# A change to a kernel

A Trainium2 kernel in raw Bass. Each change is traced through the code before it is run; then its result is given, and at the end why.

## The inputs

From the reference program:

~~~python
kernel_name = 'mk_sandwich_d1_jaxref_r8_345f2d'
~~~

The reference program's inputs, by name, type and shape:

~~~text
L0_attn_x: float32 [4, 256, 256]
L0_attn_norm_w: float32 [256]
L0_attn_in_proj_w: float32 [1024, 256]
L0_attn_conv_w: float32 [512, 1, 4]
L0_attn_conv_b: float32 [512]
L0_attn_x_proj_w: float32 [33, 512]
L0_attn_dt_w: float32 [512, 1]
L0_attn_dt_b: float32 [512]
L0_attn_A_log: float32 [512, 16]
L0_attn_D_param: float32 [512]
L0_attn_out_proj_w: float32 [256, 512]
L0_ffn_router_weight: float32 [32, 256]
L0_ffn_e_bias: float32 [32]
L0_ffn_Wg: float32 [32, 176, 256]
L0_ffn_Wu: float32 [32, 176, 256]
L0_ffn_Wd: float32 [32, 256, 176]
L0_ffn_sWg: float32 [352, 256]
L0_ffn_sWu: float32 [352, 256]
L0_ffn_sWd: float32 [256, 352]
~~~

## The kernel

This version passes the check below. Parts that the changes do not touch are left out, as marked.

~~~python
import math
from contextlib import ExitStack
import concourse.bass as bass
import numpy as np
from concourse import mybir
ALU = mybir.AluOpType
ACT = mybir.ActivationFunctionType
AX = mybir.AxisListType
F32 = mybir.dt.float32
F32R = mybir.dt.float32r
BF16 = mybir.dt.bfloat16
F16 = mybir.dt.float16
I32 = mybir.dt.int32
P = 128
BATCH, SEQ, D = 4, 256, 256
TOK = BATCH * SEQ
NT = TOK // P
HALF = 512
NH = TOK // HALF
TPH = NT // NH
KD = D // P
DI = 512
NQ = DI // P
NS = 16
KC = 4
NX = 2 * NS + 1
EPS = 1e-5
E, I, SI = 32, 176, 352
NG, TKG, TOPK = 8, 4, 8
GE = E // NG
SCALE = 2.5
NBS = (SI + P - 1) // P
WB = 2 * KD * P + D
RING = 3
assert NBS == RING
LEAD = NH * NBS
HI = I // 2
GU = 2 * I
WE = KD * GU + 2 * D
HR = P // 2
HALVES = (TOK * TOPK + E * (HR - 1)) // HR
TILES = (HALVES + 1) // 2
SLOTS = TILES
# ... lines 44 to 50 stand in the diff
BOUNDED = "DVE takes the minimum with the last expert, and a sum of zeros and ones is not negative"
TILE_WORK = XG * ROW + 2 * KD * P + 4 * I + 4 * P + YB * D + 4 * SLOTS + YB
NOWHERE = 2.0 ** 20
# ... lines 54 to 65 stand in the diff
OFF_CB = OFF_CONV + NQ * KC
OFF_XP = OFF_CB + NQ
# ... lines 68 to 70 left out
OFF_DP = OFF_AL + NQ * NS
OFF_RW = OFF_DP + NQ
# ... lines 73 to 79 stand in the diff
            return ctx.enter_context(nc.sbuf_tensor(name, shape, dt))
        def sem(name):
            return ctx.enter_context(nc.semaphore(name))
        x_sb = sb("x_sb", [P, NT, D])
        x1 = sb("x1", [P, NT, D])
        par = sb("par", [P, NPAR])
        idn = sb("idn", [P, P])
        eb = sb("eb", [P, E])
        stats = sb("stats", [P, NT, 6])
        mv = sb("mv", [P, NT, 2])
# ... lines 90 to 98 stand in the diff
            def sbe(name, shape, dt=F32):
                return early.enter_context(nc.sbuf_tensor(name, shape, dt))
# ... lines 101 to 133 left out
        with ExitStack() as routing:
            def sbr(name, shape, dt=F32):
                return routing.enter_context(nc.sbuf_tensor(name, shape, dt))
# ... lines 137 to 139 left out
            xn2 = sbr("xn2", [P, NT, D])
            xfh = sbr("xfh", [P, KD, TOK], F32R)
            xfl = sbr("xfl", [P, KD, TOK], F32R)
            rwh = sbr("rwh", [P, KD, E], F32R)
            rwl = sbr("rwl", [P, KD, E], F32R)
            wh = sbr("wh", [P, RING, WB], F32R)
            wl = sbr("wl", [P, RING, WB], F32R)
            sg = sbr("sg", [P, 2, HALF])
# ... lines 148 to 161 stand in the diff
            ct = sbr("ct", [P, 8, E])
            pos8 = sbr("pos8", [P, NT * TOPK])
            hi8 = sbr("hi8", [P, NT * TOPK], F16)
            lo8 = sbr("lo8", [P, NT * TOPK], F16)
            ones = sbr("ones", [P, NT * E])
        sfc = rt[:, 9, :]
        scores = rt[:, 10, :]
# ... lines 169 to 185 left out
        ps = ctx.enter_context(nc.psum_tensor("ps", [P, 8, HALF], F32))
        def pair(k):
            return ps[:, 2 * k:2 * k + 2, :].rearrange("p a b -> p (a b)")
        rows_d = nc.dram_tensor("token_rows", [TOK, ROW], F32, kind="Internal").ap()
        y_d = nc.dram_tensor("expert_rows", [YROWS, D], F32, kind="Internal").ap()
        b_scratch = nc.dram_tensor("b_scratch", [NS, TOK], F32, kind="Internal").ap()
# ... lines 192 to 200 left out
        dve_step = sem("dve_step")
# ... lines 202 to 235 left out
        s_hc = sem("hc_ready")
# ... lines 237 to 243 stand in the diff
        s_var3 = sem("variance3_ready")
        s_xf = sem("xf_ready")
        s_tp2 = sem("xf_transposed")
        s_lg = sem("logits_done")
        s_sc = sem("scores_ready")
        s_cmb = sem("combine_ready")
        s_rwh = sem("router_weights_high_ready")
        s_rwl = sem("router_weights_low_ready")
        s_scT = sem("scores_transposed")
        s_xh = sem("xf_high_ready")
        s_xl = sem("xf_low_ready")
        s_g = sem("gate_done")
        s_u = sem("up_done")
        s_d = sem("down_done")
        s_sg = sem("silu_gate_ready")
        s_h = sem("h_ready")
        s_hh = sem("h_high_ready")
        s_hl = sem("h_low_ready")
# ... lines 262 to 269 stand in the diff
        s_dest = sem("destinations_ready")
        s_crow = sem("token_weights_stored")
        s_mask = sem("chosen_experts_ready")
        s_rank = sem("ranks_ready")
        s_oh = sem("one_hots_ready")
        s_ohi = sem("tile_one_hots_ready")
        s_hit = sem("token_one_hots_ready")
        s_ohm = sem("one_hots_summed")
# ... lines 278 to 283 left out
        s_rows = sem("token_rows_stored")
# ... lines 285 to 308 left out
        def _(sp):
# ... lines 310 to 336 left out
            sp.dma_start(csum[:], sums_d).then_inc(s_con, 16)
            sp.wait_ge(s_dbu, NS * NQ - 1)
            sp.wait_ge(s_scan, NS * NQ - 1)
            for b in range(RING):
                sp.dma_start(wraw[:, b, :], w_shared[b]).then_inc(s_wld[b], 16)
            def load_expert(e):
                sp.dma_start(wexp[:, e * WE:(e + 1) * WE], w_exp[e]).then_inc(s_wx[e // GROUP_E], 16)
            for e in range(EARLY_E):
                load_expert(e)
            sp.wait_ge(s_yz, NQ + 1)
            sp.wait_ge(s_o, NT)
# ... lines 348 to 363 stand in the diff
            sp.wait_ge(s_dn, TILES)
            yt = y_d.rearrange("(p t k) d -> p t k d", p=P, t=NT)
            for t in range(NT):
                sp.dma_start(yall[:, t, :, :], yt[:, t, :, :]).then_inc(s_fl[t], 16)
            ot = out.rearrange("b s d -> (b s) d").rearrange("(t p) d -> p t d", p=P)
            for c in range(NT // 2):
                sp.wait_ge(s_fin, 2 * c + 2)
                sp.dma_start(ot[:, 2 * c:2 * c + 2, :], x1[:, 2 * c:2 * c + 2, :]).then_inc(s_out, 16)
            sp.wait_ge(s_out, 16 * (NT // 2))
        @block.tensor
        def _(pe):
            def keep_warm(n, bank, moving, cols):
                for _ in range(n):
                    mm = nc.tensor.matmul(ps[:, bank, 0:cols], idn[:], moving, start=True, stop=True)
                return mm
# ... lines 379 to 450 left out
            for q in range(NQ):
                for k in range(4):
# ... lines 453 to 456 left out
                    if k == 1 and q:
                        pe.wait_ge(s_yz, q)
# ... lines 459 to 464 left out
                with pe.Fori(1, 4) as j:
                    for k in range(4):
                        c_bcast(4 * j + k, (s_hc, 4 * j + (NS * q + k)))
# ... lines 468 to 473 stand in the diff
                                          start=(q == 0), stop=(q == NQ - 1))
                return mm
            def y_add_half(h):
# ... lines 477 to 518 stand in the diff
                    mm = nc.tensor.transpose(ps[:, ROUTER_BANK, t * E:(t + 1) * E], scoresT[:, t * P:(t + 1) * P],
                                             idn[0:E, 0:E])
                mm.then_inc(s_scT, 1)
            def ranks():
                pe.wait_ge(s_mask, 1)
                pe.wait_ge(s_mz, 1)
                pe.wait_ge(s_scc, 1)
                pe.wait_ge(s_con, 32)
                nc.tensor.matmul(ps[:, ROUTER_BANK, 0:(NT + 1) * E], csum[:, 0, :], mask[:], start=True, stop=False,
                                 skip_group_check=True)
                for t in range(NT):
                    rest = mask[:, t * E:(t + 1) * E].rearrange("p (a e) -> p a e", a=1).to_broadcast([P, NT - t, E])
                    mm = nc.tensor.matmul(ps[:, ROUTER_BANK, (t + 1) * E:(NT + 1) * E].rearrange("p (a e) -> p a e", e=E),
                                          csum[:, 1, :], rest, start=False, stop=(t == NT - 1), skip_group_check=True)
                mm.then_inc(s_rank, 1)
# ... lines 534 to 541 stand in the diff
                        mm = nc.tensor.matmul(ps[:, ROUTER_BANK, first:first + SLOTS], lo[:, k, :], hi[:, k, :],
# ... lines 543 to 614 stand in the diff
                pe.wait_ge(s_gat[j % XG], 16 * (j // XG + 1))
# ... lines 616 to 642 left out
            def tile_down(j, at):
# ... lines 644 to 646 left out
                for k in range(2):
                    for h in range(2):
                        mm = nc.tensor.matmul(ps[h * HR:(h + 1) * HR, YBB[j % 2], 0:D],
                                              hT[0:HI, j % 2, k * P + h * HR:k * P + (h + 1) * HR],
                                              second[0:HI, j % WBUF, KD * GU + k * D:KD * GU + (k + 1) * D] if h else
                                              wexp[0:HI, bass.ds(at + (KD * GU + k * D), D)], start=(k == 0),
# ... lines 653 to 659 stand in the diff
                if j % 8 == 0:
# ... lines 661 to 683 left out
        def _(act):
# ... lines 685 to 775 left out
            def w_high(slot, wait_load, wait_down):
                act.wait_ge(s_wld[slot], wait_load)
# ... lines 778 to 791 stand in the diff
                    act.wait_ge(s_h, step - 1)
                nc.scalar.activation(sg[:, par2, :], ps[:, GATE_BANK[par2], :], ACT.Silu).then_inc(s_sg, 1)
            def h_high(par2, step, first=False):
                act.wait_ge(s_h, step + 1)
                if not first:
                    act.wait_ge(s_d, step - 1)
                nc.scalar.copy(hh[:, par2, :], hbuf[:, par2, :]).then_inc(s_hh, 1)
            act.wait_ge(s_scan, NS * NQ)
# ... lines 800 to 856 stand in the diff
                if j >= 2:
                    act.wait_ge(s_gu, j - 1)
                nc.scalar.copy(xt[:, j % 2, :], ps[:, XTB[j % 2], 0:KD * P]).then_inc(s_xt, 1)
# ... lines 860 to 864 left out
            def copy_weights(j, at):
# ... lines 866 to 869 left out
                nc.scalar.copy(second[:, j % WBUF, :], wexp[:, bass.ds(at, WE)]).then_inc(s_sec, 1)
            def second_experts(j):
                _, ats = nc.values_load_multi_w_load_instructions(tw[0:1, SLOTS + j:SLOTS + j + 8], engines=[act.engine],
# ... lines 873 to 883 stand in the diff
                    copy_weights(j + 1, ats[(j + 1) % 8])
# ... lines 885 to 887 left out
            def expert_norm(t):
                act.wait_ge(s_nmr, t + 1)
                nc.scalar.activation(x1[:, t, :], x1[:, t, :], ACT.Identity, scale=rstd[:, t:t + 1],
                                     bias=nmr[:, t:t + 1]).then_inc(s_nrm, 1)
            for t in range(NT):
                act.wait_ge(s_var4, t + 1)
                nc.scalar.activation(sd[:, t:t + 1], mv[:, t, 1:2], ACT.Sqrt).then_inc(s_sd4, 1)
# ... lines 895 to 898 left out
        def _(pool):
# ... lines 900 to 997 left out
            def two_ranks(t):
                pool.wait_ge(s_fl[t], 16)
# ... lines 1000 to 1005 stand in the diff
                if t >= 2:
# ... lines 1007 to 1010 left out
        def _(dve):
            count = [0]
            def after(ins):
# ... lines 1014 to 1036 stand in the diff
                for t in range(g * TPH, (g + 1) * TPH):
                    last = nc.vector.bn_stats(stats[:, t, :], x_sb[:, t, :])
                after(last)
                for t in range(g * TPH, (g + 1) * TPH):
                    last = nc.vector.bn_aggr(mv[:, t, :], stats[:, t, :])
                after(last)
                after(nc.vector.tensor_scalar(dv[:, ts, 0], mv[:, ts, 1], EPS, None, ALU.add))
                nc.vector.scalar_tensor_tensor(out=dv[:, ts, 1], in0=dv[:, ts, 0], scalar=EPS, in1=mv[:, ts, 1],
                                               op0=ALU.mult, op1=ALU.add).then_inc(s_var, 1)
# ... lines 1046 to 1145 left out
            for h in range(NH):
                cols = slice(h * HALF, (h + 1) * HALF)
                dve.wait_ge(s_scan, NS * NQ)
                dve.wait_ge(s_cb, NS * NQ)
                nc.vector.tensor_tensor(hs[:, 3, cols], hs[:, 3, cols], ps[:, 4 + h, :], ALU.mult).then_inc(s_hc, 1)
            def gate_last(h):
                cols = slice(h * HALF, (h + 1) * HALF)
                dve.wait_ge(s_y, NS * NQ + h)
# ... lines 1154 to 1215 stand in the diff
                return a.rearrange("p (t g e) -> p t g e", t=NT, g=NG)
            dve.wait_ge(s_wout, 32)
            dve.wait_ge(s_scT, 1)
# ... lines 1219 to 1221 left out
            def v(slot, part):
                return rt[:, slot, part * W:(part + 1) * W].rearrange("p (t g) -> p t g", t=NT)
            def pairs(part):
                return rt[:, 1, 2 * part * W:2 * (part + 1) * W].rearrange("p (t g e) -> p t g e", t=NT, g=NG)
            even, odd = r4(sfc)[:, :, :, 0:GE:2], r4(sfc)[:, :, :, 1:GE:2]
            nc.vector.tensor_tensor(pairs(0), even, odd, ALU.max)
            after(nc.vector.tensor_tensor(pairs(1), even, odd, ALU.min))
            nc.vector.tensor_tensor(v(2, 0), pairs(0)[:, :, :, 0], pairs(0)[:, :, :, 1], ALU.max)
            nc.vector.tensor_tensor(v(2, 1), pairs(0)[:, :, :, 0], pairs(0)[:, :, :, 1], ALU.min)
# ... lines 1231 to 1236 stand in the diff
            after(nc.vector.memset(rt[:, 5, 0:NT * NG].rearrange("p (t g) -> p t g", t=NT)[:, :, TKG:NG], NO_SCORE))
# ... lines 1238 to 1244 stand in the diff
            after(nc.vector.tensor_tensor(r4(rt[:, 4, :]), r4(sfc), gm, ALU.mult))
# ... lines 1246 to 1252 stand in the diff
                                               in_to_replace=rt[:, 5, t * TOPK:(t + 1) * TOPK],
                                               in_values=rt[:, 4, t * E:(t + 1) * E], imm_value=MARK)
# ... lines 1255 to 1260 stand in the diff
                                                 op0=ALU.is_equal, op1=ALU.mult))
            after(nc.vector.tensor_reduce(rt[:, 5, 0:NT], r3(rt[:, 7, :]), AX.X, ALU.add))
# ... lines 1263 to 1265 left out
            nc.vector.scalar_tensor_tensor(out=cwd[:, :, 0:E], in0=r3(rt[:, 7, :]), scalar=SCALE, in1=inv,
                                           op0=ALU.mult, op1=ALU.mult).then_inc(s_cmb, 1)
# ... lines 1268 to 1274 stand in the diff
            dve.wait_ge(s_rank, 1)
            after(nc.vector.tensor_scalar(tiles, count_ps, HR / 2 - 0.5, 1.0 / HR, ALU.add, ALU.mult))
# ... lines 1277 to 1293 left out
            def one_hot(dst, first, n, values):
                src = iotas[:, first * TOPK:(first + n) * TOPK].rearrange("p (s k) -> p s k", k=TOPK)
                val = values.rearrange("p (a k) -> p a k", a=1).to_broadcast([P, n, TOPK])
# ... lines 1297 to 1307 stand in the diff
            after(last)
            nc.vector.tensor_reduce(ct[0:SLOTS, 7, 0:2], ct[0:SLOTS, 5:7, :], AX.X, ALU.add).then_inc(s_tec, 1)
            slot_ps = ps[:, ROUTER_BANK, (NT + 1) * E:(NT + 1) * E + SLOTS]
            expert_ps = ps[0:1, UP_BANK[0], 0:2 * SLOTS].rearrange("a (h j) -> a h j", h=2)
            dve.wait_ge(s_ohm, NT)
            nc.vector.tensor_scalar(gidx[:], slot_ps, 1.0, 1.0, ALU.max, ALU.subtract).then_inc(s_idx, 1)
            nc.vector.tensor_scalar(zpad[:], slot_ps, 0.0, NOWHERE, ALU.is_equal, ALU.mult).then_inc(s_pad, 1)
# ... lines 1315 to 1318 left out
            GUB, THB, YBB = (0, 1), (4, 5), (7, 6)
# ... lines 1320 to 1386 left out
def kernel(**inputs):
# ... lines 1388 to 1394 left out
    params = np.concatenate([
        rows(a("attn_norm_w"), KD).reshape(P, -1),
        rows(a("attn_conv_w").reshape(DI, KC), NQ).reshape(P, -1),
        rows(a("attn_conv_b"), NQ).reshape(P, -1),
        rows(a("attn_x_proj_w").T, NQ).reshape(P, -1),
        rows(a("attn_dt_w"), NQ).reshape(P, -1),
# ... lines 1401 to 1404 left out
    ], axis=1)
# ... lines 1406 to 1412 left out
    gate_up = np.concatenate([a("ffn_Wg"), a("ffn_Wu")], axis=1).transpose(0, 2, 1)
    down = np.zeros((E, P, 2, D), np.float32)
    down[:, :HI] = a("ffn_Wd").transpose(0, 2, 1).reshape(E, 2, HI, D).transpose(0, 2, 1, 3)
    w_exp = np.concatenate([gate_up.reshape(E, KD, P, GU).transpose(0, 2, 1, 3).reshape(E, P, KD * GU),
# ... lines 1417 to 1423 stand in the diff
    sel_row = np.zeros((NX, P), np.float32)
# ... lines 1425 to 1448 left out
~~~

## The check

Each version is built for the chip and then run in the instruction-level simulator with its race detector on. The run must end, and the outputs must be finite and agree with the reference within bounds. A version can fail by a data race, a semaphore race, a deadlock, NaN or inf, wrong values, a read of memory that it has not written, or a refusal by the build. The simulator fills memory that was never written with NaN and refuses most reads of bytes that still belong to an earlier tile.

## Change 1, to the kernel above

~~~diff
--- before.py
+++ after.py
@@ -44,7 +44,7 @@
 AHEAD = 4
 assert TILES % AHEAD == 0
 ROW = D + 2 * E
-EARLY_E, SECOND_E, THIRD_E = 13, 20, 28
+EARLY_E, SECOND_E = 13, 20
 GROUP_E = 4
 XG, YB, WBUF = 4, 4, 4
 BIG = 1.5 * 2 ** 23
@@ -54,12 +54,15 @@
 YROWS = TOK * TOPK
 GATE_BANK, UP_BANK = (4, 7), (5, 6)
 ROUTER_BANK = UP_BANK[1]
-LOGIT_BANK = (ROUTER_BANK, 1)
+LOGIT_BANK = (ROUTER_BANK, GATE_BANK[1])
 IN_ORDER = (0, 1, 2, 4, 3, 5, 6, 7)
 IN_SLOT = (2, 3, 0, 2, 1, 0, 3, 2)
 QUARTER = TOK // 4
 WARM_START, WARM_BETWEEN, WARM_IN_PROJ, WARM_SOFTPLUS, WARM_SCAN = 6, 8, 4, 5, 5
-WARM_INDEX, WARM_STEP, WARM_TILES = 8, 2, 12
+WARM_TILES = 8
+OHB = 3
+PAIR = 2
+NPAIR = NT // PAIR
 MARK, NO_SCORE = -3.0e38, 3.0e38
 OFF_NW = 0
 OFF_CONV = OFF_NW + KD
@@ -73,7 +76,8 @@
 OFF_TOK = OFF_RW + KD * E
 OFF_LANE64 = OFF_TOK + NT
 OFF_IOTA = OFF_LANE64 + 1
-NPAR = OFF_IOTA + 2
+OFF_EPS = OFF_IOTA + 2
+NPAR = OFF_EPS + 1
 def build(nc, x, w_in, params, w_out, e_bias, w_shared, w_exp, ident_d, sel_row_d, sel_c_d, sums_d, iotas_d, out):
     with ExitStack() as ctx:
         def sb(name, shape, dt=F32):
@@ -90,9 +94,12 @@
         sd = sb("sd", [P, NT])
         rstd = sb("rstd", [P, NT])
         nmr = sb("nmr", [P, NT])
+        nm1 = sb("nm1", [P, NT])
+        nm2 = sb("nm2", [P, NT])
         dv = sb("dv", [P, NT, 2])
         sdv = sb("sdv", [P, NT, 2])
         rdv = sb("rdv", [P, NT, 2])
+        mv2, sd2, rstd2 = dv, sdv[:, :, 0], sdv[:, :, 1]
         a_sb = sb("a_sb", [P, NQ * NS])
         csum = sb("csum", [P, 2, P], BF16)
         with ExitStack() as early:
@@ -148,14 +155,13 @@
             hbuf = sbr("hbuf", [P, 2, HALF])
             hh = sbr("hh", [P, 2, HALF], F32R)
             hl = sbr("hl", [P, 2, HALF], F32R)
-            sumsT = sbr("sumsT", [P, KD, TOK])
-            used = EARLY_E * WE + 3 * RING * WB + TOK + NT * D + 2 * KD * TOK + 2 * KD * E + 8 * HALF + KD * TOK
+            used = EARLY_E * WE + 3 * RING * WB + TOK + NT * D + 2 * KD * TOK + 2 * KD * E + 8 * HALF
             sbr("late_experts", [P, E * WE - used])
             iotas = sbr("iotas", [P, (P + SLOTS) * TOPK], F16)
-            lo1 = sbr("lo1", [P, 2, P * TOPK], F16)
-            hi1 = sbr("hi1", [P, 2, SLOTS * TOPK], F16)
-            hit = sbr("hit", [P, 2, SLOTS * TOPK], F16)
-            sbr("tile_work", [P, TILE_WORK - (P + SLOTS) * TOPK // 2 - (P + 2 * SLOTS) * TOPK])
+            lo1 = sbr("lo1", [P, OHB, P * TOPK], F16)
+            hi1 = sbr("hi1", [P, OHB, SLOTS * TOPK], F16)
+            hit = sbr("hit", [P, OHB, SLOTS * TOPK], F16)
+            sbr("tile_work", [P, TILE_WORK - ((P + SLOTS) + OHB * (P + 2 * SLOTS)) * TOPK // 2])
             rt = sbr("rt", [P, 11, NT * E])
             cwd = sbr("cwd", [P, NT, 2 * E])
             mask = sbr("mask", [P, (NT + 1) * E], BF16)
@@ -237,7 +243,6 @@
         s_y = sem("y_added")
         s_yz = sem("yz_ready")
         s_o = sem("out_proj_done")
-        s_r = sem("last_residual_sum_ready")
         s_sd2 = sem("deviation2_ready")
         s_sd3 = sem("deviation3_ready")
         s_var2 = sem("variance2_ready")
@@ -262,8 +267,9 @@
         s_wld = [sem(f"expert_weights_loaded{k}") for k in range(RING)]
         s_wh = sem("w_high_ready")
         s_wl = sem("w_low_ready")
-        s_acc = sem("sums_copied")
-        s_tp3 = sem("sums_transposed")
+        s_nm = sem("norm2_scales_ready")
+        s_m1 = sem("norm1_shift_ready")
+        s_x2 = sem("x2_shifted")
         s_ysh = sem("shared_sums_ready")
         s_scc = sem("scores_copied")
         s_mz = sem("mask_padding_zeroed")
@@ -348,16 +354,18 @@
             sp.dma_start(iotas[:], iotas_d).then_inc(s_con, 16)
             sp.wait_ge(s_wl, NBS)
             load_expert(EARLY_E)
+            rows_t = rows_d.rearrange("(t p) c -> p t c", p=P)
+            for g in range(NH):
+                ts = slice(g * TPH, (g + 1) * TPH)
+                sp.wait_ge(s_xf, TPH * (g + 1))
+                sp.dma_start(rows_t[:, ts, 0:D], xn2[:, ts, :]).then_inc(s_rows, 16)
             sp.wait_ge(s_u, LEAD)
             sp.wait_ge(s_rows, 32)
             for e in range(EARLY_E + 1, SECOND_E):
                 load_expert(e)
             sp.wait_ge(s_d, LEAD)
             sp.wait_ge(s_tx, 3)
-            for e in range(SECOND_E, THIRD_E):
-                load_expert(e)
-            sp.wait_ge(s_tp3, NT)
-            for e in range(THIRD_E, E):
+            for e in range(SECOND_E, E):
                 load_expert(e)
             for k in range(YB):
                 sp.wait_ge(s_sca[k], 16 * ((TILES - k + YB - 1) // YB))
@@ -468,6 +476,8 @@
                         y_add((k - 1) % 4, (s_hc, 4 * j + (NS * q + k)))
                         if k == 2:
                             y_skip(q, j)
+            def tile_sum(t):
+                return ps[:, t // PAIR, t % PAIR * D:(t % PAIR + 1) * D]
             def out_proj(t, blocks):
                 for q in blocks:
                     mm = nc.tensor.matmul(ps[:, t, 0:D], sz[:, q, t * P:(t + 1) * P], wout[:, q, :],
@@ -477,42 +487,45 @@
                 pe.wait_ge(s_hc, NS * NQ + h)
                 nc.tensor.matmul(ps[:, 6 + h, :], idn[:], hs[:, 3, h * HALF:(h + 1) * HALF], start=False, stop=True,
                                  skip_group_check=True).then_inc(s_y, 1)
+            def transpose_xf(g):
+                for t in range(g * PAIR, (g + 1) * PAIR):
+                    pe.wait_ge(s_xf, t + 1)
+                    for k in range(KD):
+                        mm = nc.tensor.transpose(ps[:, g, t % PAIR * D + k * P:t % PAIR * D + (k + 1) * P],
+                                                 xn2[:, t, k * P:(k + 1) * P], idn[:])
+                mm.then_inc(s_tp2, 1)
             pe.wait_ge(s_wout, 32)
             y_add_half(0)
             pe.wait_ge(s_scan, NS * NQ)
             out_proj(0, range(NQ - 1))
+            y_add_half(1)
             pe.wait_ge(s_yz, NQ)
             out_proj(0, [NQ - 1]).then_inc(s_o, 1)
             for t in range(1, TPH):
                 out_proj(t, range(NQ)).then_inc(s_o, 1)
-            y_add_half(1)
             out_proj(TPH, range(NQ - 1))
             pe.wait_ge(s_yz, NQ + 1)
             out_proj(TPH, [NQ - 1]).then_inc(s_o, 1)
-            for t in range(TPH + 1, NT):
-                out_proj(t, range(NQ)).then_inc(s_o, 1)
-            def transpose_xf(g):
-                for t in range(g * TPH, (g + 1) * TPH):
-                    pe.wait_ge(s_xf, t + 1)
-                    for k in range(KD):
-                        mm = nc.tensor.transpose(ps[:, 2 * k + g, (t % TPH) * P:(t % TPH + 1) * P],
-                                                 xn2[:, t, k * P:(k + 1) * P], idn[:])
-                mm.then_inc(s_tp2, 1)
+            out_proj(TPH + 1, range(NQ)).then_inc(s_o, 1)
+            transpose_xf(0)
+            out_proj(TPH + 2, range(NQ)).then_inc(s_o, 1)
+            out_proj(TPH + 3, range(NQ)).then_inc(s_o, 1)
+            transpose_xf(1)
             def from_parts(dst, high, low, cols, x_wait=None):
                 parts = [(w, xfh, k) for k in range(KD) for w in (high, low)] + [(high, xfl, k) for k in range(KD)]
                 for n, (w, r, k) in enumerate(parts):
-                    if x_wait is not None and r is xfh and w is high:
-                        pe.wait_ge(s_xh, x_wait + k + 1)
-                    if x_wait is not None and r is xfl:
-                        pe.wait_ge(s_xl, x_wait + k + 1)
+                    if x_wait is not None and n == 0:
+                        pe.wait_ge(s_xh, x_wait)
+                    if x_wait is not None and r is xfl and k == 0:
+                        pe.wait_ge(s_xl, x_wait)
                     mm = nc.tensor.matmul(dst, w[k], r[:, k, cols], start=(n == 0), stop=(n == len(parts) - 1),
                                           skip_group_check=True)
                 return mm
             def logits(h):
-                pe.wait_ge(s_xl, KD * (h + 1))
                 pe.wait_ge(s_rwl, 1)
+                pe.wait_ge(s_var2, NPAIR)
                 from_parts(ps[0:E, LOGIT_BANK[h], :], [rwh[:, k, :] for k in range(KD)], [rwl[:, k, :] for k in range(KD)],
-                           slice(h * HALF, (h + 1) * HALF)).then_inc(s_lg, 1)
+                           slice(h * HALF, (h + 1) * HALF), NPAIR // NH * (h + 1)).then_inc(s_lg, 1)
             def transpose_scores():
                 pe.wait_ge(s_sc, NH)
                 for t in range(NT):
@@ -534,8 +547,8 @@
             def slot_tokens():
                 first = (NT + 1) * E
                 for t in range(NT):
-                    lo = lo1[:, t % 2, :].rearrange("p (s k) -> p k s", k=TOPK)
-                    hi = hit[:, t % 2, :].rearrange("p (s k) -> p k s", k=TOPK)
+                    lo = lo1[:, t % OHB, :].rearrange("p (s k) -> p k s", k=TOPK)
+                    hi = hit[:, t % OHB, :].rearrange("p (s k) -> p k s", k=TOPK)
                     pe.wait_ge(s_hit, t + 1)
                     pe.wait_ge(s_oh, t + 1)
                     for k in range(TOPK):
@@ -543,72 +556,59 @@
                                               start=(t == 0 and k == 0), stop=(t == NT - 1 and k == TOPK - 1),
                                               skip_group_check=True)
                     mm.then_inc(s_ohm, 1)
-                    keep_warm(WARM_STEP, GATE_BANK[0], idn[:], P)
+                    if t == 1:
+                        shared_down(3)
+                    if t == 4:
+                        shared_down(4)
             def tile_experts():
                 pe.wait_ge(s_tec, 1)
+                pe.wait_ge(s_h, LEAD)
                 for h in range(2):
                     mm = nc.tensor.matmul(ps[0:1, UP_BANK[0], h * SLOTS:(h + 1) * SLOTS], ct[0:SLOTS, 7, h:h + 1],
                                           idn[0:SLOTS, 0:SLOTS], start=True, stop=True, skip_group_check=True)
                 mm.then_inc(s_tem, 1)
-            def three(dst, w_cols, rhs_h, rhs_l, slot, start, stop):
-                for n, (w, r) in enumerate(((wh, rhs_h), (wh, rhs_l), (wl, rhs_h))):
-                    mm = nc.tensor.matmul(dst, w[:, slot, w_cols], r, start=(start and n == 0), stop=(stop and n == 2),
-                                          skip_group_check=True)
-                return mm
-            def gate_up(half, par2, slot, b, step, up_bank, up_wait, first=False, x_wait=None, between=None):
+            def gate_up(i):
+                half, par2, slot = i // NBS, i % 2, i % NBS
                 cols = slice(half * HALF, (half + 1) * HALF)
-                pe.wait_ge(s_wl, b + 1)
-                if not first:
-                    pe.wait_ge(s_sg, step - 1)
+                pe.wait_ge(s_wl, slot + 1)
+                if i >= 2:
+                    pe.wait_ge(s_sg, i - 1)
                 def weights(w, which):
                     return [w[:, slot, (which * KD + k) * P:(which * KD + k + 1) * P] for k in range(KD)]
-                from_parts(ps[:, GATE_BANK[par2], :], weights(wh, 0), weights(wl, 0), cols, x_wait).then_inc(s_g, 1)
-                if between is not None:
-                    between()
-                if up_wait is not None:
-                    pe.wait_ge(*up_wait)
-                from_parts(ps[:, up_bank, :], weights(wh, 1), weights(wl, 1), cols).then_inc(s_u, 1)
-            def down(half, par2, slot, steps, first, last):
-                pe.wait_ge(s_hl, steps)
-                for dblk in range(KD):
-                    mm = three(ps[:, 2 * dblk + half, :], slice(2 * KD * P + dblk * P, 2 * KD * P + (dblk + 1) * P),
-                               hh[:, par2, :], hl[:, par2, :], slot, first, last)
+                from_parts(ps[:, GATE_BANK[par2], :], weights(wh, 0), weights(wl, 0), cols,
+                           NPAIR // NH * (half + 1)).then_inc(s_g, 1)
+                if i:
+                    pe.wait_ge(s_h, i)
+                from_parts(ps[:, UP_BANK[0], :], weights(wh, 1), weights(wl, 1), cols).then_inc(s_u, 1)
+            def shared_down(i):
+                half, par2, slot = i // NBS, i % 2, i % NBS
+                pe.wait_ge(s_hl, i + 1)
+                for t in range(TPH):
+                    rows = slice(t * P, (t + 1) * P)
+                    for n, (h, w) in enumerate(((hh, wh), (hh, wl), (hl, wh))):
+                        mm = nc.tensor.matmul(tile_sum(half * TPH + t), h[:, par2, rows],
+                                              w[:, slot, 2 * KD * P:2 * KD * P + D], start=(slot == 0 and n == 0),
+                                              stop=(slot == NBS - 1 and n == 2), skip_group_check=True)
                 mm.then_inc(s_d, 1)
-            def shared_down(i):
-                down(i // NBS, i % 2, i % NBS, i + 1, i % NBS == 0, False)
-            transpose_xf(0)
-            keep_warm(WARM_BETWEEN, 1, idn[:], P)
-            pe.wait_ge(s_r, 1)
-            def transpose_sums(h):
-                pe.wait_ge(s_acc, KD * (h + 1))
-                for t in range(h * TPH, (h + 1) * TPH):
-                    for k in range(KD):
-                        bank, col = 2 * (t % TPH // 2) + h, t % 2 * D + k * P
-                        mm = nc.tensor.transpose(ps[:, bank, col:col + P], sumsT[:, k, t * P:(t + 1) * P], idn[:])
-                    mm.then_inc(s_tp3, 1)
-            for i in range(LEAD):
-                if i == NBS:
-                    logits(1)
-                    transpose_scores()
-                    shared_down(i - 1)
-                gate_up(i // NBS, i % 2, i % NBS, i % NBS, i, UP_BANK[0], (s_h, i) if i else None, i < 2,
-                        None if i else 0)
-                if i == 0:
-                    logits(0)
-                if i == NBS - 1:
-                    transpose_xf(1)
-                if i == LEAD - 1:
-                    ranks()
-                if i and i != NBS:
-                    shared_down(i - 1)
-                if i == NBS + 1:
-                    transpose_sums(0)
-            shared_down(LEAD - 1)
-            pe.wait_ge(s_sg, LEAD)
-            keep_warm(WARM_INDEX, GATE_BANK[0], idn[:], P)
+            logits(0)
+            transpose_xf(2)
+            gate_up(0)
+            transpose_xf(3)
+            logits(1)
+            transpose_scores()
+            gate_up(1)
+            gate_up(2)
+            shared_down(0)
+            gate_up(3)
+            shared_down(1)
+            ranks()
+            gate_up(4)
+            shared_down(2)
+            gate_up(5)
             slot_tokens()
             tile_experts()
-            transpose_sums(1)
+            shared_down(5)
+            pe.wait_ge(s_sg, LEAD)
             keep_warm(WARM_TILES, GATE_BANK[0], idn[:], P)
             GUB, XTB, THB, YBB = (0, 1), (2, 3), (4, 5), (7, 6)
             def rows_in(j):
@@ -653,7 +653,7 @@
                                               stop=(k == 1), skip_group_check=True)
                 mm.then_inc(s_dn, 1)
             pe.wait_ge(s_te, 1)
-            pe.wait_ge(s_ysh, NT)
+            pe.wait_ge(s_ysh, NPAIR)
             rows_in(0)
             held = []
             for j in range(TILES):
@@ -778,14 +778,26 @@
                 if wait_down is not None:
                     act.wait_ge(s_d, wait_down)
                 nc.scalar.copy(wh[:, slot, :], wraw[:, slot, :]).then_inc(s_wh, 1)
-            def deviation(g, s_v, s_dev):
-                ts = slice(g * TPH, (g + 1) * TPH)
-                act.wait_ge(s_v, g + 1)
-                nc.scalar.activation(sd[:, ts], mv[:, ts, 1], ACT.Sqrt).then_inc(s_dev, 1)
+            eps = par[:, OFF_EPS:OFF_EPS + 1]
+            def deviation1(g):
+                ts = slice(g * PAIR, (g + 1) * PAIR)
+                act.wait_ge(s_var2, g + 1)
+                nc.scalar.activation(sd[:, ts], mv[:, ts, 1], ACT.Sqrt, bias=eps).then_inc(s_sd2, 1)
+            def deviation2(g):
+                ts = slice(g * PAIR, (g + 1) * PAIR)
+                act.wait_ge(s_var3, g + 1)
+                nc.scalar.activation(sd2[:, ts], mv2[:, ts, 1], ACT.Sqrt, bias=eps).then_inc(s_sd3, 1)
+            def norm_x2(g):
+                act.wait_ge(s_nm, g + 1)
+                for t in range(g * PAIR, (g + 1) * PAIR):
+                    nc.scalar.activation(xn2[:, t, :], x_sb[:, t, :], ACT.Identity, scale=rstd2[:, t:t + 1],
+                                         bias=nm2[:, t:t + 1]).then_inc(s_xf, 1)
+            def pair_columns(x, g):
+                return x[:, :, g * PAIR * P:(g + 1) * PAIR * P].rearrange("p k (t c) -> p t k c", t=PAIR)
             def x_high(g):
                 act.wait_ge(s_tp2, g + 1)
-                for k in range(KD):
-                    nc.scalar.copy(xfh[:, k, g * HALF:(g + 1) * HALF], ps[:, 2 * k + g, :]).then_inc(s_xh, 1)
+                nc.scalar.copy(pair_columns(xfh, g), ps[:, g, :].rearrange("p (t k c) -> p t k c", t=PAIR, k=KD)
+                               ).then_inc(s_xh, 1)
             def silu_gate(par2, step, first=False):
                 act.wait_ge(s_g, step + 1)
                 if not first:
@@ -800,57 +812,58 @@
             for b in range(NBS):
                 w_high(b, 16, None)
             nc.scalar.copy(rwh[:], par[:, OFF_RW:OFF_RW + KD * E].rearrange("p (k e) -> p k e", k=KD)).then_inc(s_rwh, 1)
-            deviation(0, s_var2, s_sd2)
-            deviation(0, s_var3, s_sd3)
+            nc.scalar.preload_act_table_set("sqrt_and_others")
+            deviation1(0)
+            deviation2(0)
+            deviation1(1)
+            norm_x2(0)
+            deviation2(1)
+            deviation1(2)
+            norm_x2(1)
             x_high(0)
-            deviation(1, s_var2, s_sd2)
-            rows_t = rows_d.rearrange("(t p) c -> p t c", p=P)
-            def store_rows(g):
-                ts = slice(g * TPH, (g + 1) * TPH)
-                act.wait_ge(s_xf, TPH * (g + 1))
-                nc.scalar.dma_start(rows_t[:, ts, 0:D], xn2[:, ts, :]).then_inc(s_rows, 16)
-            def copy_sums(h):
-                act.wait_ge(s_d, NBS * (h + 1))
-                for k in range(KD):
-                    nc.scalar.copy(sumsT[:, k, h * HALF:(h + 1) * HALF], ps[:, 2 * k + h, :]).then_inc(s_acc, 1)
-            def shared_out(h):
-                for t in range(h * TPH, (h + 1) * TPH):
-                    bank, col = 2 * (t % TPH // 2) + h, t % 2 * D
-                    act.wait_ge(s_tp3, t // 2 * 2 + 2)
-                    nc.scalar.copy(x1[:, t, :], ps[:, bank, col:col + D]).then_inc(s_ysh, 1)
-            store_rows(0)
-            for i in range(LEAD):
-                silu_gate(i % 2, i, i < 2)
-                if i == 1:
-                    deviation(1, s_var3, s_sd3)
-                if i == NBS - 1:
-                    x_high(1)
-                h_high(i % 2, i, i < 2)
-                if i == NBS - 1:
-                    for h in range(NH):
-                        act.wait_ge(s_lg, h + 1)
-                        nc.scalar.activation(scoresT[:, h * HALF:(h + 1) * HALF], ps[0:E, LOGIT_BANK[h], :],
-                                             ACT.Sigmoid).then_inc(s_sc, 1)
-                    store_rows(1)
-                if i == NBS:
-                    act.wait_ge(s_scT, 1)
-                    nc.scalar.copy(scores, ps[:, ROUTER_BANK, 0:NT * E]).then_inc(s_scc, 1)
-                if i == NBS + 1:
-                    copy_sums(0)
-            shared_out(0)
-            act.wait_ge(s_cmb, 1)
-            act.wait_ge(s_dest, 1)
-            nc.scalar.dma_start(rows_t[:, :, D:ROW], cwd[:]).then_inc(s_crow, 16)
+            deviation2(2)
+            deviation1(3)
+            norm_x2(2)
+            x_high(1)
+            deviation2(3)
+            nc.scalar.preload_act_table_set("sigmoid_and_others")
+            norm_x2(3)
+            def scores_half(h):
+                act.wait_ge(s_lg, h + 1)
+                nc.scalar.activation(scoresT[:, h * HALF:(h + 1) * HALF], ps[0:E, LOGIT_BANK[h], :],
+                                     ACT.Sigmoid).then_inc(s_sc, 1)
+            def shared_out(g):
+                act.wait_ge(s_d, NBS * (g * PAIR // TPH + 1))
+                nc.scalar.copy(x1[:, g * PAIR:(g + 1) * PAIR, :], ps[:, g, :].rearrange("p (t d) -> p t d", t=PAIR)
+                               ).then_inc(s_ysh, 1)
             def token_one_hots(t):
                 act.wait_ge(s_ohi, t + 1)
-                if t >= 2:
-                    act.wait_ge(s_ohm, t - 1)
-                nc.scalar.activation(hit[:, t % 2, :], hi1[:, t % 2, :], ACT.Copy,
+                if t >= OHB:
+                    act.wait_ge(s_ohm, t - OHB + 1)
+                nc.scalar.activation(hit[:, t % OHB, :], hi1[:, t % OHB, :], ACT.Copy,
                                      scale=par[:, OFF_TOK + t:OFF_TOK + t + 1]).then_inc(s_hit, 1)
-            copy_sums(1)
+            scores_half(0)
+            x_high(2)
+            x_high(3)
+            scores_half(1)
+            nc.scalar.preload_act_table_set("silu_and_others")
+            silu_gate(0, 0, True)
+            act.wait_ge(s_scT, 1)
+            nc.scalar.copy(scores, ps[:, ROUTER_BANK, 0:NT * E]).then_inc(s_scc, 1)
+            for i in range(1, LEAD):
+                silu_gate(i % 2, i, i < 2)
+                h_high((i - 1) % 2, i - 1, i < 3)
+                if i == LEAD - 2:
+                    act.wait_ge(s_cmb, 1)
+                    act.wait_ge(s_dest, 1)
+                    nc.scalar.dma_start(rows_d.rearrange("(t p) c -> p t c", p=P)[:, :, D:ROW], cwd[:]).then_inc(s_crow, 16)
             for t in range(NT):
                 token_one_hots(t)
-            shared_out(1)
+                if t == 2:
+                    h_high((LEAD - 1) % 2, LEAD - 1)
+                if t == 4:
+                    shared_out(0)
+                    shared_out(1)
             GUB, XTB = (0, 1), (2, 3)
             def copy_rows(j):
                 act.wait_ge(s_tx, j + 1)
@@ -873,11 +886,19 @@
                                                                   min_val=0, max_val=(E - 1) * WE,
                                                                   skip_runtime_bounds_check_because=BOUNDED)
                 return ats
+            def shift_x2(t):
+                if t == 0:
+                    act.wait_ge(s_m1, 1)
+                nc.scalar.activation(x_sb[:, t, :], x_sb[:, t, :], ACT.Identity, bias=nm1[:, t:t + 1]).then_inc(s_x2, 1)
             act.wait_ge(s_te, 1)
             ats = second_experts(0)
             copy_weights(0, ats[0])
+            shared_out(2)
+            shared_out(3)
             copy_rows(0)
             for j in range(TILES):
+                if YB <= j < YB + NT:
+                    shift_x2(j - YB)
                 if j + 1 < TILES:
                     if (j + 1) % 8 == 0:
                         ats = second_experts(j + 1)
@@ -1000,6 +1021,7 @@
                 nc.gpsimd.tensor_tensor(part[:, t, :], yall[:, t, 6, :], yall[:, t, 7, :], ALU.add).then_inc(s_p2, 1)
             def residual(t):
                 pool.wait_ge(s_nrm, t + 1)
+                pool.wait_ge(s_x2, t + 1)
                 nc.gpsimd.tensor_tensor(x1[:, t, :], x_sb[:, t, :], x1[:, t, :], ALU.add).then_inc(s_fin, 1)
             for t in range(NT):
                 two_ranks(t)
@@ -1014,23 +1036,6 @@
                 count[0] += 1
                 ins.then_inc(dve_step, 1)
                 dve.wait_ge(dve_step, count[0])
-            def aggregate(g, s_ready):
-                for t in range(g * TPH, (g + 1) * TPH):
-                    last = nc.vector.bn_aggr(mv[:, t, :], stats[:, t, :])
-                after(last)
-                ts = slice(g * TPH, (g + 1) * TPH)
-                nc.vector.tensor_scalar(mv[:, ts, 1], mv[:, ts, 1], EPS, None, ALU.add).then_inc(s_ready, 1)
-            def moments(src, g, s_ready):
-                for t in range(g * TPH, (g + 1) * TPH):
-                    last = nc.vector.bn_stats(stats[:, t, :], src(t))
-                after(last)
-                aggregate(g, s_ready)
-            def inverse(g, s_dev):
-                ts = slice(g * TPH, (g + 1) * TPH)
-                dve.wait_ge(s_dev, g + 1)
-                after(nc.vector.reciprocal(rstd[:, ts], sd[:, ts]))
-            def normed(dst, src, t):
-                return nc.vector.tensor_scalar(dst, src, mv[:, t, 0:1], rstd[:, t:t + 1], ALU.subtract, ALU.mult)
             def both_norms(g):
                 ts = slice(g * TPH, (g + 1) * TPH)
                 dve.wait_ge(s_x[g], 16)
@@ -1154,62 +1159,73 @@
                 nc.vector.tensor_tensor(sz[:, NQ - 1, cols], ps[:, 6 + h, :], sz[:, NQ - 1, cols],
                                         ALU.mult).then_inc(s_yz, 1)
             gate_last(0)
-            def resid(t):
-                dve.wait_ge(s_o, t + 1)
-                return nc.vector.tensor_tensor(x1[:, t, :], ps[:, t, 0:D], x1[:, t, :], ALU.add)
-            def norm_sum(g):
-                inverse(g, s_sd2)
-                for t in range(g * TPH, (g + 1) * TPH):
-                    last = normed(x1[:, t, :], x1[:, t, :], t)
-                return last
-            def norm_x2(g):
-                inverse(g, s_sd3)
-                for t in range(g * TPH, (g + 1) * TPH):
-                    normed(xn2[:, t, :], x_sb[:, t, :], t).then_inc(s_xf, 1)
+            nc.vector.memset(ones[:], 1.0)
+            nc.vector.memset(mask[:, NT * E:(NT + 1) * E], 0.0).then_inc(s_mz, 1)
+            gate_last(1)
+            def pair_of(g):
+                return range(g * PAIR, (g + 1) * PAIR)
+            def attn_sum(g):
+                for t in pair_of(g):
+                    dve.wait_ge(s_o, t + 1)
+                    after(nc.vector.tensor_tensor(x1[:, t, :], ps[:, t, 0:D], x1[:, t, :], ALU.add))
+                    last = nc.vector.bn_stats(stats[:, t, :], x1[:, t, :])
+                after(last)
+                for t in pair_of(g):
+                    last = nc.vector.bn_aggr(mv[:, t, :], stats[:, t, :])
+                last.then_inc(s_var2, 1)
             def make_x2(g):
-                for t in range(g * TPH, (g + 1) * TPH):
-                    last = nc.vector.tensor_tensor(x_sb[:, t, :], x_sb[:, t, :], x1[:, t, :], ALU.add)
-                return last
+                ts = slice(g * PAIR, (g + 1) * PAIR)
+                dve.wait_ge(s_sd2, g + 1)
+                after(nc.vector.reciprocal(rstd[:, ts], sd[:, ts]))
+                for t in pair_of(g):
+                    last = nc.vector.scalar_tensor_tensor(out=x_sb[:, t, :], in0=x1[:, t, :], scalar=rstd[:, t:t + 1],
+                                                          in1=x_sb[:, t, :], op0=ALU.mult, op1=ALU.add)
+                after(last)
+                for t in pair_of(g):
+                    last = nc.vector.bn_stats(stats[:, t, :], x_sb[:, t, :])
+                after(last)
+                for t in pair_of(g):
+                    last = nc.vector.bn_aggr(mv2[:, t, :], stats[:, t, :])
+                last.then_inc(s_var3, 1)
+            def norm2_scales(g):
+                ts = slice(g * PAIR, (g + 1) * PAIR)
+                dve.wait_ge(s_sd3, g + 1)
+                after(nc.vector.reciprocal(rstd2[:, ts], sd2[:, ts]))
+                nc.vector.scalar_tensor_tensor(out=nm2[:, ts], in0=mv2[:, ts, 0], scalar=-1.0, in1=rstd2[:, ts],
+                                               op0=ALU.mult, op1=ALU.mult).then_inc(s_nm, 1)
             def x_low(g):
-                for k in range(KD):
-                    cols = slice(g * HALF, (g + 1) * HALF)
-                    dve.wait_ge(s_xh, KD * g + k + 1)
-                    nc.vector.tensor_tensor(xfl[:, k, cols], ps[:, 2 * k + g, :], xfh[:, k, cols].bitcast(F32),
-                                            ALU.subtract).then_inc(s_xl, 1)
-            def shared_step(par2, step):
+                dve.wait_ge(s_xh, g + 1)
+                cols = slice(g * PAIR * P, (g + 1) * PAIR * P)
+                nc.vector.tensor_tensor(xfl[:, :, cols].rearrange("p k (t c) -> p t k c", t=PAIR),
+                                        ps[:, g, :].rearrange("p (t k c) -> p t k c", t=PAIR, k=KD),
+                                        xfh[:, :, cols].bitcast(F32).rearrange("p k (t c) -> p t k c", t=PAIR),
+                                        ALU.subtract).then_inc(s_xl, 1)
+            def shared_step(step):
                 dve.wait_ge(s_sg, step + 1)
                 dve.wait_ge(s_u, step + 1)
                 if step >= 2:
                     dve.wait_ge(s_hl, step - 1)
-                nc.vector.tensor_tensor(hbuf[:, par2, :], ps[:, UP_BANK[0], :], sg[:, par2, :], ALU.mult).then_inc(s_h, 1)
+                nc.vector.tensor_tensor(hbuf[:, step % 2, :], ps[:, UP_BANK[0], :], sg[:, step % 2, :],
+                                        ALU.mult).then_inc(s_h, 1)
             dve.wait_ge(s_x1, NT)
-            dve.wait_ge(s_yz, NQ)
-            nc.vector.memset(ones[:], 1.0)
-            nc.vector.memset(mask[:, NT * E:(NT + 1) * E], 0.0).then_inc(s_mz, 1)
-            for t in range(TPH):
-                after(resid(t))
-                last = nc.vector.bn_stats(stats[:, t, :], x1[:, t, :])
-            after(last)
-            aggregate(0, s_var2)
-            gate_last(1)
-            after(norm_sum(0))
-            after(make_x2(0))
-            moments(lambda t: x_sb[:, t, :], 0, s_var3)
-            norm_x2(0)
-            for t in range(TPH, NT):
-                last = resid(t)
-            last.then_inc(s_r, 1)
+            attn_sum(0)
+            make_x2(0)
+            attn_sum(1)
+            norm2_scales(0)
+            make_x2(1)
+            attn_sum(2)
+            norm2_scales(1)
+            make_x2(2)
             x_low(0)
-            dve.wait_ge(s_r, 1)
-            moments(lambda t: x1[:, t, :], 1, s_var2)
-            after(norm_sum(1))
-            shared_step(0, 0)
-            after(make_x2(1))
-            moments(lambda t: x_sb[:, t, :], 1, s_var3)
-            shared_step(1, 1)
-            norm_x2(1)
-            shared_step(0, 2)
+            attn_sum(3)
+            norm2_scales(2)
             x_low(1)
+            make_x2(3)
+            norm2_scales(3)
+            nc.vector.scalar_tensor_tensor(out=nm1[:], in0=mv[:, :, 0], scalar=-1.0, in1=rstd[:], op0=ALU.mult,
+                                           op1=ALU.mult).then_inc(s_m1, 1)
+            x_low(2)
+            x_low(3)
             def r3(a):
                 return a.rearrange("p (t e) -> p t e", t=NT)
             def r4(a):
@@ -1231,6 +1247,7 @@
             after(nc.vector.tensor_tensor(v(2, 2), pairs(1)[:, :, :, 0], pairs(1)[:, :, :, 1], ALU.max))
             after(nc.vector.tensor_tensor(v(2, 3), v(2, 1), v(2, 2), ALU.max))
             after(nc.vector.tensor_tensor(v(3, 0), v(2, 0), v(2, 3), ALU.add))
+            shared_step(0)
             for t in range(NT):
                 last = nc.vector.max(rt[:, 5, t * NG:(t + 1) * NG], v(3, 0)[:, t, :])
             after(last)
@@ -1238,7 +1255,7 @@
             for t in range(NT):
                 last = nc.vector.match_replace(out=v(3, 1)[:, t, :], in_to_replace=rt[:, 5, t * NG:(t + 1) * NG],
                                                in_values=v(3, 0)[:, t, :], imm_value=MARK)
-            shared_step(1, 3)
+            shared_step(1)
             after(last)
             after(nc.vector.tensor_scalar(v(2, 0), v(3, 1), MARK, None, ALU.is_equal))
             gm = rt[:, 2, 0:W].rearrange("p (t g e) -> p t g e", t=NT, e=1).to_broadcast([P, NT, NG, GE])
@@ -1246,7 +1263,7 @@
             after(nc.vector.tensor_scalar(rt[:, 4, :], rt[:, 4, :], 0.0, None, ALU.add))
             for t in range(NT):
                 last = nc.vector.max(rt[:, 5, t * TOPK:(t + 1) * TOPK], rt[:, 4, t * E:(t + 1) * E])
-            shared_step(0, 4)
+            shared_step(2)
             after(last)
             for t in range(NT):
                 last = nc.vector.match_replace(out=rt[:, 6, t * E:(t + 1) * E],
@@ -1255,6 +1272,7 @@
             after(last)
             chosen = rt[:, 6, :]
             nc.vector.tensor_scalar(mask[:, 0:NT * E], chosen, MARK, None, ALU.is_equal).then_inc(s_mask, 1)
+            shared_step(3)
             dve.wait_ge(s_mask, 1)
             dve.wait_ge(s_scc, 1)
             after(nc.vector.scalar_tensor_tensor(out=rt[:, 7, :], in0=chosen, scalar=MARK, in1=scores,
@@ -1268,7 +1286,7 @@
             after(nc.vector.tensor_tensor_scan(rt[:, 8, :], ones[:], mask[:, 0:NT * E], 0.0, ALU.mult, ALU.add))
             nc.vector.tensor_scalar(cwd[:, :, E:2 * E], r3(rt[:, 8, :]), par[:, OFF_LANE64:OFF_LANE64 + 1], None,
                                     ALU.add).then_inc(s_dest, 1)
-            shared_step(1, 5)
+            shared_step(4)
             count_ps = ps[:, ROUTER_BANK, NT * E:(NT + 1) * E]
             rank_ps = ps[:, ROUTER_BANK, 0:NT * E]
             tiles, upto, base = ct[:, 0, :], ct[:, 1, :], ct[:, 2, :]
@@ -1297,11 +1315,13 @@
                 return nc.vector.tensor_tensor(dst.rearrange("p (s k) -> p s k", k=TOPK), src, val, ALU.is_equal)
             dve.wait_ge(s_con, 32)
             for t in range(NT):
-                if t >= 2:
-                    dve.wait_ge(s_ohm, t - 1)
+                if t >= OHB:
+                    dve.wait_ge(s_ohm, t - OHB + 1)
                 ks = slice(t * TOPK, (t + 1) * TOPK)
-                one_hot(hi1[:, t % 2, :], P, SLOTS, hi8[:, ks]).then_inc(s_ohi, 1)
-                one_hot(lo1[:, t % 2, :], 0, P, lo8[:, ks]).then_inc(s_oh, 1)
+                one_hot(hi1[:, t % OHB, :], P, SLOTS, hi8[:, ks]).then_inc(s_ohi, 1)
+                one_hot(lo1[:, t % OHB, :], 0, P, lo8[:, ks]).then_inc(s_oh, 1)
+                if t == 1:
+                    shared_step(5)
             for h in range(2):
                 last = nc.vector.tensor_scalar(ct[0:SLOTS, 5 + h, :], upto[0:SLOTS, :],
                                                par[0:SLOTS, OFF_IOTA + h:OFF_IOTA + h + 1], None, ALU.is_le)
@@ -1417,7 +1437,8 @@
                             down.reshape(E, P, 2 * D)], axis=2)
     tokens = np.arange(P, dtype=np.float32)[:, None] + P * np.arange(NT, dtype=np.float32)[None, :] + 1
     lane = np.arange(P, dtype=np.float32)[:, None]
-    params = np.concatenate([params, tokens, NT * TOPK * lane - 1, 2 * lane, 2 * lane + 1], axis=1)
+    params = np.concatenate([params, tokens, NT * TOPK * lane - 1, 2 * lane, 2 * lane + 1,
+                             np.full((P, 1), EPS, np.float32)], axis=1)
     sums = np.stack([np.triu(np.ones((P, P)), 1), np.ones((P, P))], axis=1).astype(ml_dtypes.bfloat16)
     counted = np.concatenate([np.arange(1, P + 1), np.arange(SLOTS)])
     iotas = np.tile(np.repeat(counted, TOPK).astype(np.float16), (P, 1))
~~~

### Trace

1. The diff in order:
- Constants: THIRD_E goes; LOGIT_BANK becomes (6, 7); OHB = 3, PAIR = 2, NPAIR = 4; an EPS column joins `par`.
- SBUF: adds nm1, nm2; mv2/sd2/rstd2 alias dv/sdv; sumsT goes; lo1, hi1, hit become three deep.
- Semaphores: s_r, s_acc, s_tp3 go; s_nm, s_m1, s_x2 arrive.
- SP: stores xn2 rows itself; experts 20..31 load in one block.
- PE: y_add_half(1) moves earlier; transposes go per pair into bank g; `shared_down` writes token-major sums into banks 0..3; new step order.
- ACT: Sqrt with bias, norm_x2, table preloads, pair copies, shift_x2.
- Pool: residual also waits s_x2.
- DVE: attn_sum, make_x2, norm2_scales, x_low per pair; shared_step moved.
- Host: an EPS column is appended.

2. Space. lo1+hi1+hit plus iotas take ((128+80) + 3*(128+160))*8/2 = 832 + 3456 = 4288 words. TILE_WORK is 1280+512+704+512+1024+320+4 = 4356, so the filler is 68 words and positive. `used` drops the sumsT term together with sumsT, so the layout stays consistent. EPS is the last `par` column on both sides (OFF_IOTA+2). These close.

3. Does the out-projection and norm pipeline deadlock? PE issues out_proj 0..5, transpose_xf(0), 6, 7, transpose_xf(1). DVE: attn_sum(0) needs s_o 2; attn_sum(1) needs 4; attn_sum(2) needs 6, which is out_proj(5), ahead of the s_xf wait. x_low(0) needs x_high(0), which needs s_tp2 1, which needs norm_x2(0), whose s_nm 1 comes after attn_sum(1). attn_sum(3) needs s_o 8, issued after transpose_xf(0). On ACT, deviation1(3) waits s_var2 4 and x_high(1) waits s_tp2 2; norm2_scales(2) needs s_sd3 3, produced before deviation1(3). make_x2(3) follows x_low(1), whose x_high(1) precedes deviation2(3). No cycle.

4. Banks in that stretch. transpose_xf(0) writes bank 0 after s_xf 2, which follows attn_sum(0)'s read of banks 0 and 1. Out_proj(6) and (7) write banks 6 and 7 after s_yz NQ+1, which follows gate_last(0) and gate_last(1). Logits use banks 6 and 7 after `pe.wait_ge(s_var2, NPAIR)`, so attn_sum(3) has read them. gate_up(1) rewrites bank 7 after transpose_scores waited s_sc 2. Ordered.

5. Aliases. mv2 is dv and is written by bn_aggr before deviation2 reads it through s_var3. rstd2 is written before nm2, both with waits. Omitting the mean in make_x2 shifts each token by a constant, which LayerNorm removes; nm1 restores it in shift_x2 for j = 4..11, and Pool waits `s_x2`. For t = 0 ACT waits s_m1, which DVE raises after its last read of x_sb. This closes.

6. Shared-expert order. gate_up(1) waits s_h 1; shared_step(0) needs s_sg 1 and s_u 1, both available. ranks waits s_mask, raised after shared_step(2), whose s_u 3 is gate_up(2). gate_up(4) waits s_h 4, from shared_step(3) after the mask. shared_step(5) stands after one-hot t = 1 and needs s_hl 4 and s_u 6, both before slot_tokens blocks. h_high(5) at t = 2 needs s_d 4, from shared_down(3) after t = 1. shared_down(5) needs s_hl 6, whose producer lines are left out but whose s_hh count is unchanged. No cycle in the printed lines.

7. Expert loads. Experts 14..19 end at word 20*1216 = 24320, reaching xfl on the printed sizes; s_u 6 follows all xfh/xfl reads, and s_rows 32 covers xn2. The rest wait s_d 6, after all wh/hh/hl reads. This closes.

8. Now the new accumulation:
`def tile_sum(t): return ps[:, t // PAIR, t % PAIR * D:(t % PAIR + 1) * D]`, with matmuls `start=(slot == 0 and n == 0)`.
Tiles 0 and 1 share bank 0: columns 0..255 and 256..511, all 128 partitions. Is the accumulation of tile 0 intact across slots 0, 1, 2?

9. shared_down(0), slot 0. t=0, n=0 has start=True: bank 0's bits clear, columns 0..255 are written and their bits set. n=1, 2 add. Then t=1, n=0 has start=True in the same bank and the same four quadrants. The Trainium skill's PSUM page states that `first_mm` clears the bits of the whole 2 KiB bank over the quadrants written, not only the columns of its output, while data stays. So the bits of columns 0..255 clear; columns 256..511 are set. t=2 and t=3 repeat this in bank 1.

10. shared_down(1), slot 1. t=0, n=0 has start=False and writes columns 0..255, whose bits are clear: by the same page it overwrites and sets the bits. The slot-0 partial sum of tile 0 is gone. n=1, 2 then add. t=1 has its bits set and accumulates properly. shared_down(2) adds to both. Final: tile 0 holds blocks 1+2 only; tile 1 holds 0+1+2. Tiles 2, 4 and 6 lose block 0 likewise (half 1 through shared_down(3), (4), (5) in banks 2 and 3).

11. Could something between restore it? Between shared_down(0) and (1) stands gate_up(3), banks 4, 5 and 7; no copy out of banks 0..3 occurs until shared_out after s_d 3. The old `down` gave each group `2 * dblk + half` a whole bank of 512 columns, so no second start touched it. `skip_group_check=True` only silences a group check. Nothing in the printed lines saves the sum.

12. Size of the effect. Each even tile's shared-expert output lacks its first 128 of 352 inner channels before `expert_norm`. That is half the tokens with a large finite error; nothing is unwritten or NaN.

13. Other new accesses: shared_out(2) and (3) read banks 2 and 3 after s_d 6, and rows_in into bank 2 waits s_ysh 4. `preload_act_table_set` is a builder call about which the Trainium skill does not say; it touches no tensor. The one-hot depth waits `s_ohm, t - OHB + 1`, t=3 needing 1, matches slot reuse.

14. Weighing: ordering and space close in the printed lines, and the paired tile sums in one bank lose block 0 on every schedule. The forecast is finite but wrong output values.

Verdict before the run: it gives wrong values (chance of passing: 14 in 100).

### Result

The version failed with a data race.

~~~text
PsumBankConflict: PSUM bank conflict (core 0): Activation READ(ps) and the earlier DVE READ(ps) both use PSUM bank 6, partitions 0-31, and nothing orders them: the earlier instruction is DVE instruction #266 and engine Activation is only synchronized with DVE instructions through #265.
Prior Instruction I-8210 : DVE TensorTensor wait:S[scores_transposed]>=1 out=[dt.float32@rt_set+2304:[[2816, 128], [1, 256]]] in=[dt.float32@ps_set+3072:[[4096, 128], [1, 256]], dt.float32@eb_set:[[32, 128], [0, 8], [1, 32]]] op=AluOpType.add  update:S[dve_step]++1
Current Instruction I-5140 : ACT TensorCopy wait:S[scores_transposed]>=1 out=[dt.float32@rt_set+2560:[[2816, 128], [1, 256]]] in=[dt.float32@ps_set+3072:[[4096, 128], [1, 256]]]  update:S[scores_copied]++1
~~~

## Trying a fix

The message pairs two readers of bank 6, `ROUTER_BANK`: ACT's copy into `scores` (I-5140) and DVE's add with `eb` (I-8210). Both wait only for `s_scT` 1. Before the change the copy followed `h_high` of step 2, whose `s_h` 3 in turn is no earlier than the printed `shared_step(0, 2)`, and `silu_gate` of step 3; the new copy follows just `silu_gate(0, 0, True)`, so no later DVE work is awaited. A repair must order the readers. DVE waiting for `s_scc` 1 does so without a cycle: the copy needs only `s_g` 1 and `s_scT` 1. Separately, steps 9 and 10 hold: the odd tile's start clears the even tile's written bits. Only the pair's first matmul may start; its clear lets the odd tile overwrite first.

~~~diff
--- before.py
+++ after.py
@@ -588,5 +588,6 @@
                     for n, (h, w) in enumerate(((hh, wh), (hh, wl), (hl, wh))):
                         mm = nc.tensor.matmul(tile_sum(half * TPH + t), h[:, par2, rows],
-                                              w[:, slot, 2 * KD * P:2 * KD * P + D], start=(slot == 0 and n == 0),
+                                              w[:, slot, 2 * KD * P:2 * KD * P + D],
+                                              start=(slot == 0 and n == 0 and t % PAIR == 0),
                                               stop=(slot == NBS - 1 and n == 2), skip_group_check=True)
                 mm.then_inc(s_d, 1)
@@ -1233,4 +1234,5 @@
             dve.wait_ge(s_wout, 32)
             dve.wait_ge(s_scT, 1)
+            dve.wait_ge(s_scc, 1)
             ebb = eb[:].rearrange("p (a e) -> p a e", a=1).to_broadcast([P, NT, E])
             after(nc.vector.tensor_tensor(r3(sfc), r3(ps[:, ROUTER_BANK, 0:NT * E]), ebb, ALU.add))
~~~

The DVE add now follows ACT's completed copy, and each pair bank has one start for all three slots, so both tile sums survive. DVE has issued `x_low(3)` before the new wait, so PE can reach `transpose_scores` and no cycle arises. No space or count changes. The remaining risk is a hidden race: `x_high(0)` may now write `xfh` while the last out-projections read `sz` or `wout`, whose placement is left out. A pass is more likely than not. Chance of passing: 70 in 100.

The patched version passed the check.

The run confirms both edits together; neither was tested alone, nor was the patched version run on a chip. The race is cured: DVE's add now waits for ACT's copy, giving up their overlap. The cause misplaces the old order: `silu_gate(i % 2, i, i < 2)` and `h_high(i % 2, i, i < 2)` at `i == NBS` are both step 3. That the copy "needs only `s_g` 1 and `s_scT` 1" is false too: before the copy ACT also waits for `s_lg` 2 and `s_tp2` 4.

## Why change 1 failed

The deciding rule is on the Trainium skill's PSUM page: two engines may not access one bank and quadrant together, reads included. One increment of `s_scT` released both readers, and the wait in front of the copy, in `silu_gate(0, 0, True)`, is only on `s_g`.

The old kernel had the same copy, protected by its place. It stood behind `h_high(1, 3)` at `i == NBS`, which waits `s_h` for 4. DVE raises that in `shared_step(1, 3)`, after the bias add. Step 2's `s_h` 3 would not have protected it: `shared_step(0, 2)` stands before DVE's wait for `s_scT`.

The second fault rests on the same page: a start clears the written bits of the whole bank over the quadrants it writes, so two sums open in one bank and quadrant may have at most one start between them, on the first matmul there.

The page measured ScalarE and VectorE reads raising `PSUM_COLLISION` with mostly wrong data, so overlapping reads would be expected to give wrong data on a chip; this kernel there: not run.

The trace in hindsight. Step 4 ended with "Ordered." after following bank 6 only to the logits; its "transpose_scores waited s_sc 2" is about bank 7. It never listed who reads bank 6 after the transposes, nor did step 6, though the copy had moved ahead of the loop. Step 14's claim that ordering closes was therefore false.

The bias add is left out of the kernel as first printed and of the first diff, but its place could be inferred. DVE waits `s_scT`, then reads `r4(sfc)`, and waited `s_scc` only after the mask, so `sfc` very likely came from bank 6.

Steps 8 to 12 recount the lost sums correctly; step 11 wrongly lists bank 4 for `gate_up(3)`, which uses only `GATE_BANK[1]` and `UP_BANK[0]`, banks 7 and 5; the conclusion does not rest on it. The first run stopped before it could show that fault, so its effect alone is not run. The patched version lacks it: `t % PAIR == 0` leaves one start per bank, and the odd tile overwrites on cleared bits.

To carry over. When a PSUM read moves earlier on its queue, list every access by another engine to the same bank and quadrant, whichever semaphore releases it, and check that waits order the two, two reads included. A wait dropped from in front of the read may have been the only order.
